# A change to a kernel

A Trainium2 kernel in Tile for eight cores. Each change is traced through the code before it is run; then its result is given, and at the end why.

## The inputs

From the reference program:

~~~python
kernel_name = 'mk_sandwich_d1_jaxref_r8_8b7ca4'
~~~

The reference program's inputs, by name, type and shape, before any split over the cores:

~~~text
L0_attn_x: bfloat16 [8, 512, 128]
L0_attn_w_qkv: bfloat16 [192, 128]
L0_attn_w_proj: bfloat16 [128, 128]
L0_attn_q_gain: bfloat16 [16]
L0_ffn_centroids: bfloat16 [8, 128]
L0_ffn_ln_g: bfloat16 [8, 128]
L0_ffn_ln_b: bfloat16 [8, 128]
L0_ffn_W1: bfloat16 [8, 128, 512]
L0_ffn_b1: bfloat16 [8, 512]
L0_ffn_W2: bfloat16 [8, 512, 128]
L0_ffn_b2: bfloat16 [8, 128]
~~~

## The kernel

This version passes the check below.

~~~python
import math
import numpy as np
from concourse import mybir
F32 = mybir.dt.float32
BF16 = mybir.dt.bfloat16
F16 = mybir.dt.float16
ALU = mybir.AluOpType
AF = mybir.ActivationFunctionType
AX = mybir.AxisListType
EPS32 = float(np.finfo(np.float32).eps)
LN_EPS = 1e-5
SHIFT = 8.0
SQ8 = math.sqrt(8.0)
CLIP_BF = 9.9837779998779297e-09
ACT_E = (2, 5)
def input_shard_spec():
    return {"L0_attn_x": (("core_a", "core_b", "hbm"), None, None)}
def _rope_tables():
    inv = (1.0 / np.float32(10000.0) ** (np.arange(0, 8, 2, dtype=np.float32) / np.float32(8))).astype(np.float32)
    fr = np.outer(np.arange(512, dtype=np.float32), inv).astype(np.float32)
    c, s = np.cos(fr), np.sin(fr)
    t = np.concatenate([c, c, s, -s], axis=1).astype(np.float32)
    return np.ascontiguousarray(t.reshape(4, 128, 16).transpose(1, 0, 2).reshape(128, 64))
def kernel(tc, ins, outs):
    nc = tc.nc
    x_d = ins["L0_attn_x"]
    wqkv_d, wproj_d, gain_d = ins["L0_attn_w_qkv"], ins["L0_attn_w_proj"], ins["L0_attn_q_gain"]
    cent_d, lng_d, lnb_d = ins["L0_ffn_centroids"], ins["L0_ffn_ln_g"], ins["L0_ffn_ln_b"]
    w1_d, b1_d, w2_d, b2_d = ins["L0_ffn_W1"], ins["L0_ffn_b1"], ins["L0_ffn_W2"], ins["L0_ffn_b2"]
    out = outs[0]
    rope_d = nc.inline_tensor(_rope_tables(), name="rope_tab")
    import contextlib
    with contextlib.ExitStack() as st:
        cp = st.enter_context(tc.sbuf_pool(name="const", bufs=1))
        wk = st.enter_context(tc.sbuf_pool(name="work", bufs=2))
        pp = st.enter_context(tc.sbuf_pool(name="probs", bufs=8))
        hp = st.enter_context(tc.sbuf_pool(name="hpool", bufs=4))
        ps_s = st.enter_context(tc.psum_pool(name="ps_s", bufs=3))
        ps_w = st.enter_context(tc.psum_pool(name="ps_w", bufs=4))
        ps_o = st.enter_context(tc.psum_pool(name="ps_o", bufs=1))
        def wtile(shape, dt, name):
            return ps_w.tile(shape, dt, tag="w", name=name)
        nc.scalar.preload_act_table_set("natural_log_exp_and_others")
        wq = cp.tile([96, 2, 128], BF16, name="wq")
        nc.sync.dma_start(out=wq[:], in_=wqkv_d[:, :].rearrange("(a p) d -> p a d", p=96))
        x_sb = cp.tile([128, 4, 128], BF16, name="x_sb")
        nc.scalar.dma_start(out=x_sb[:], in_=x_d[0, :, :].rearrange("(c p) d -> p c d", p=128))
        rope = cp.tile([128, 4, 16], F32, name="rope")
        nc.sync.dma_start(out=rope[:].rearrange("p c d -> p (c d)"), in_=rope_d[:, :])
        gain = cp.tile([128, 16], BF16, name="gain")
        nc.sync.dma_start(out=gain[:], in_=gain_d[:].partition_broadcast(128))
        w1 = cp.tile([128, 8, 512], BF16, name="w1")
        w2 = cp.tile([128, 8, 4, 128], BF16, name="w2")
        small = cp.tile([8, 7, 128], BF16, name="small")
        nc.sync.dma_start(out=small[:, 1, :], in_=lng_d[:, :])
        nc.sync.dma_start(out=w1[:, 0:4, :], in_=w1_d[0:4, :, :].rearrange("e d f -> d e f"))
        wp = cp.tile([128, 128], BF16, name="wp")
        nc.sync.dma_start(out=wp[:], in_=wproj_d[:, :])
        nc.sync.dma_start(out=w1[:, 4:8, :], in_=w1_d[4:8, :, :].rearrange("e d f -> d e f"))
        nc.sync.dma_start(out=small[:, 0, :], in_=cent_d[:, :])
        nc.sync.dma_start(out=small[:, 2, :], in_=lnb_d[:, :])
        nc.sync.dma_start(out=small[:, 3:7, :].rearrange("p a d -> p (a d)"), in_=b1_d[:, :])
        b2r = cp.tile([8, 128], BF16, name="b2r")
        nc.sync.dma_start(out=b2r[:], in_=b2_d[:, :])
        for hf in range(2):
            es = slice(hf * 4, hf * 4 + 4)
            nc.sync.dma_start(out=w2[:, es, :, :], in_=w2_d[es, :, :].rearrange("e (p j) d -> p e j d", j=4))
        onesf = cp.tile([128, 128], F16, name="onesf")
        nc.gpsimd.memset(onesf[:], 1.0)
        ident = cp.tile([128, 128], F16, name="ident")
        nc.gpsimd.affine_select(out=ident[:], in_=onesf[:], pattern=[[1, 128]], compare_op=ALU.is_equal,
                                fill=0.0, base=0, channel_multiplier=-1)
        identb = cp.tile([128, 128], BF16, name="identb")
        nc.gpsimd.tensor_copy(identb[:], ident[:])
        qkpad = cp.tile([128, 4, 5, 4, 32], F16, name="qkpad")
        nc.gpsimd.memset(qkpad[:, 0, :, :, :], 1.0)
        vaug = cp.tile([128, 4, 4, 9], F16, name="vaug")
        nc.gpsimd.memset(vaug[:], 1.0)
        nc.gpsimd.memset(qkpad[:, 1:4, :, :, :], 1.0)
        nhalf = cp.tile([128, 2], F32, name="nhalf")
        nc.gpsimd.memset(nhalf[:], -0.5)
        desc = cp.tile([128, 8], F32, name="desc")
        nc.gpsimd.iota(desc[:], pattern=[[-1, 8]], base=8, channel_multiplier=0, allow_small_or_imprecise_dtypes=True)
        def ternary(wv, np_, ng, name, dt):
            shp = [np_, ng, 64]
            ss = wk.tile([np_, ng], F32, name=name + "ss")
            nc.vector.tensor_reduce(out=ss[:], in_=wv, axis=AX.X, op=ALU.add, apply_absolute_value=True)
            sc = wk.tile([np_, ng], BF16, name=name + "sc")
            nc.vector.tensor_scalar(out=sc[:], in0=ss[:], scalar1=1.0 / 64, scalar2=CLIP_BF, op0=ALU.mult, op1=ALU.max)
            th = wk.tile([np_, ng], F32, name=name + "th")
            nc.vector.tensor_scalar(out=th[:], in0=sc[:], scalar1=0.5 + 2.0 ** -9, scalar2=None, op0=ALU.mult)
            thb = th[:].unsqueeze(2).to_broadcast(shp)
            a = wk.tile(shp, BF16, name=name + "a")
            b = wk.tile(shp, BF16, name=name + "b")
            nc.vector.scalar_tensor_tensor(out=a[:], in0=wv, scalar=1.0, in1=thb, op0=ALU.mult, op1=ALU.is_gt)
            nc.vector.scalar_tensor_tensor(out=b[:], in0=wv, scalar=-1.0, in1=thb, op0=ALU.mult, op1=ALU.is_gt)
            nc.vector.tensor_tensor(out=a[:], in0=a[:], in1=b[:], op=ALU.subtract)
            nc.vector.tensor_tensor(out=a[:], in0=a[:], in1=sc[:].unsqueeze(2).to_broadcast(shp), op=ALU.mult)
            nc.vector.tensor_tensor(out=b[:], in0=a[:], in1=wv, op=ALU.subtract)
            wt = wk.tile(shp, dt, name=name + "wt")
            nc.vector.tensor_tensor(out=wt[:], in0=wv, in1=b[:], op=ALU.add)
            return wt
        wqt = ternary(wq[:].rearrange("p a (g k) -> p (a g) k", k=64), 96, 4, "tq", BF16)
        wT = cp.tile([128, 352], BF16, name="wT")
        pt = wtile([128, 2, 96], BF16, "pt_wq")
        for a in range(2):
            nc.tensor.transpose(pt[:, a, :], wqt[:, 2 * a:2 * a + 2, :].rearrange("p g k -> p (g k)"), identb[:96, :96])
        ptf = pt[:].rearrange("p a k -> p (a k)")
        nc.vector.tensor_copy(wT[:, 0:160], ptf[:, 0:160])
        ph4 = ptf[:, 0:160].rearrange("p (h t d) -> p h t d", t=2, d=4)
        wsw = wT[:, 160:320].rearrange("p (h t d) -> p h t d", t=2, d=4)
        nc.scalar.copy(wsw[:, :, 0, :], ph4[:, :, 1, :])
        nc.vector.tensor_copy(wsw[:, :, 1, :], ph4[:, :, 0, :])
        nc.scalar.copy(wT[:, 320:352], ptf[:, 160:192])
        mv = cp.tile([128, 4, 2], F32, name="mv")
        for c in range(4):
            bs = wk.tile([128, 6], F32, name="bs")
            nc.vector.bn_stats(out=bs[:], in_=x_sb[:, c, :])
            nc.vector.bn_aggr(out=mv[:, c, :], in_=bs[:])
        vare = cp.tile([128, 4], F32, name="vare")
        nc.vector.tensor_scalar(out=vare[:], in0=mv[:, :, 1], scalar1=LN_EPS, scalar2=None, op0=ALU.add)
        rstd = cp.tile([128, 4], F32, name="rstd")
        nc.scalar.activation(rstd[:], vare[:], AF.Ln)
        nc.scalar.activation(rstd[:], rstd[:], AF.Exp, scale=-0.5)
        nmr = cp.tile([128, 4], F32, name="nmr")
        nc.vector.scalar_tensor_tensor(out=nmr[:], in0=mv[:, :, 0], scalar=-1.0, in1=rstd[:], op0=ALU.mult, op1=ALU.mult)
        epsc = cp.tile([128, 1], F32, name="epsc")
        nc.gpsimd.memset(epsc[:], EPS32)
        gb = cp.tile([128, 20], F32, name="gb")
        nc.gpsimd.memset(gb[:, 16:20], 1.0)
        nc.vector.tensor_scalar(out=gb[:, 0:16], in0=gain[:], scalar1=1.0 / SQ8, scalar2=None, op0=ALU.mult)
        aug = cp.tile([128, 16], F32, name="aug")
        nc.vector.scalar_tensor_tensor(out=aug[:], in0=gain[:], scalar=-1.0, in1=gain[:], op0=ALU.mult, op1=ALU.max)
        augs = cp.tile([128, 4, 4], F16, name="augs")
        nc.vector.tensor_scalar(out=augs[:], in0=aug[:].rearrange("p (r g) -> p g r", g=4), scalar1=-SQ8, scalar2=SHIFT, op0=ALU.mult, op1=ALU.add)
        for c in range(4):
            nc.gpsimd.tensor_copy(qkpad[:, c, 0:4, :, 8], augs[:])
        xl = cp.tile([128, 4, 128], F16, name="xl")
        xT = cp.tile([128, 4, 128], F16, name="xT")
        qkT = cp.tile([128, 5, 512], F16, name="qkT")
        for c in range(4):
            nc.scalar.activation(xl[:, c, :], x_sb[:, c, :], AF.Identity, scale=rstd[:, c:c + 1], bias=nmr[:, c:c + 1])
            px = wtile([128, 128], F16, "px")
            nc.tensor.transpose(px[:], xl[:, c, :], ident[:])
            nc.vector.tensor_copy(xT[:, c, :], px[:])
        def prep(c):
            pq = wtile([128, 352], F32, "pq")
            nc.tensor.matmul(pq[:], lhsT=xT[:, c, :], rhs=wT[:], start=True, stop=True)
            qk3 = pq[:, 0:160].rearrange("p (h d) -> p h d", d=8)
            qs3 = pq[:, 160:320].rearrange("p (h d) -> p h d", d=8)
            sq = wk.tile([128, 20, 8], F32, name="sq")
            nc.scalar.activation(sq[:], qk3, AF.Square)
            ssq = wk.tile([128, 20], F32, name="ssq")
            nc.vector.tensor_reduce(out=ssq[:], in_=sq[:], axis=AX.X, op=ALU.add)
            R = wk.tile([128, 20], F32, name="R")
            nc.scalar.activation(R[:], ssq[:], AF.Ln, scale=0.125, bias=epsc[:])
            nc.scalar.activation(R[:], R[:], AF.Exp, scale=-0.5)
            tA = wk.tile([128, 20, 8], F32, name="tA")
            tB = wk.tile([128, 20, 8], F32, name="tB")
            nc.vector.tensor_tensor(out=tA[:], in0=qk3, in1=rope[:, c, 0:8].unsqueeze(1).to_broadcast([128, 20, 8]), op=ALU.mult)
            nc.vector.tensor_tensor(out=tB[:], in0=qs3, in1=rope[:, c, 8:16].unsqueeze(1).to_broadcast([128, 20, 8]), op=ALU.mult)
            nc.vector.tensor_tensor(out=tA[:], in0=tA[:], in1=tB[:], op=ALU.add)
            nc.vector.tensor_tensor(out=R[:], in0=R[:], in1=gb[:], op=ALU.mult)
            nc.vector.tensor_tensor(out=qkpad[:, c, 0:4, :, 0:8].rearrange("p g r d -> p r g d"),
                                    in0=tA[:, 0:16, :].rearrange("p (r g) d -> p r g d", g=4),
                                    in1=R[:, 0:16].rearrange("p (r g) -> p r g", g=4).unsqueeze(3).to_broadcast([128, 4, 4, 8]), op=ALU.mult)
            nc.vector.tensor_tensor(out=qkpad[:, c, 4, :, 0:8], in0=tA[:, 16:20, :],
                                    in1=R[:, 16:20].unsqueeze(2).to_broadcast([128, 4, 8]), op=ALU.mult)
            nc.scalar.copy(vaug[:, c, :, 0:8], pq[:, 320:352].rearrange("p (h d) -> p h d", d=8))
            pk = wtile([128, 5, 128], F16, "pk")
            for g in range(5):
                nc.tensor.transpose(pk[:, g, :], qkpad[:, c, g, :, :].rearrange("p r d -> p (r d)"), ident[:])
            nc.vector.tensor_copy(qkT[:, :, c * 128:(c + 1) * 128], pk[:])
        def attn(c):
            po = ps_o.tile([128, 16, 9], F32, name="po")
            first = True
            for kb in range(c + 1):
                for r in range(4):
                    s = ps_s.tile([128, 4, 128], F32, tag="s", name="s")
                    nc.tensor.matmul(s[:], lhsT=qkT[32 * r:32 * r + 9, 4, kb * 128:(kb + 1) * 128],
                                     rhs=qkT[32 * r:32 * r + 9, 0:4, c * 128:(c + 1) * 128], start=True, stop=True)
                    P = pp.tile([128, 4, 128], F16, tag="P", name="P")
                    nc.scalar.activation(P[:], s[:], AF.Exp)
                    if kb == c:
                        nc.gpsimd.affine_select(out=P[:], in_=P[:], pattern=[[0, 4], [1, 128]], compare_op=ALU.is_ge,
                                                fill=0.0, base=0, channel_multiplier=-1)
                    for g in range(4):
                        h = 4 * r + g
                        nc.tensor.matmul(po[:, h, :], lhsT=P[:, g, :], rhs=vaug[:, kb, r, :],
                                         start=first, stop=(kb == c), skip_group_check=True)
                        first = False
            return po
        small_T = cp.tile([128, 7, 8], BF16, name="small_T")
        w1g = cp.tile([128, 8, 512], BF16, name="w1g")
        lngT = cp.tile([128, 8], F32, name="lngT")
        b1p = cp.tile([128, 8, 4], BF16, name="b1p")
        negb = cp.tile([128, 8, 4], F32, name="negb")
        wpT = cp.tile([128, 128], BF16, name="wpT")
        b2s = cp.tile([128, 128], BF16, name="b2s")
        esel = cp.tile([128, 8, 128], BF16, name="esel")
        b1rows = cp.tile([128, 128], BF16, name="b1rows")
        ind = cp.tile([128, len(ACT_E), 4, 128], BF16, name="ind")
        bm = cp.tile([128, 8, 4, 8], BF16, name="bm")
        dve_e = [e for e in range(8) if e not in ACT_E]
        def prep_moe_a():
            p1 = wtile([128, 8], BF16, "p_g")
            nc.tensor.transpose(p1[:], small[:, 1, :], identb[:8, :8])
            nc.vector.tensor_copy(lngT[:], p1[:])
            for e in range(8):
                eng = nc.gpsimd if e % 2 else nc.vector
                eng.tensor_scalar(out=w1g[:, e, :], in0=w1[:, e, :], scalar1=lngT[:, e:e + 1], scalar2=None, op0=ALU.mult)
            nc.gpsimd.memset(ind[:], 1.0)
            for i, e in enumerate(ACT_E):
                nc.gpsimd.affine_select(out=ind[:, i, :, :], in_=ind[:, i, :, :], pattern=[[-1, 4], [0, 128]], compare_op=ALU.is_equal,
                                        fill=0.0, base=-4 * e, channel_multiplier=1)
            nc.gpsimd.memset(esel[:], 1.0)
            nc.gpsimd.affine_select(out=esel[:], in_=esel[:], pattern=[[-1, 8], [0, 128]], compare_op=ALU.is_equal,
                                    fill=0.0, base=0, channel_multiplier=1)
            nc.gpsimd.memset(b1rows[:], 0.0)
            nc.gpsimd.memset(b2s[:], 0.0)
            nc.gpsimd.memset(bm[:], 0.0)
        def prep_moe_b():
            wpt = ternary(wp[:].rearrange("p (g k) -> p g k", k=64), 128, 2, "tp", BF16)
            p0 = wtile([128, 128], BF16, "p_wp")
            nc.tensor.transpose(p0[:], wpt[:].rearrange("p g k -> p (g k)"), identb[:])
            nc.vector.tensor_copy(wpT[:], p0[:])
            p1 = wtile([128, 7, 8], BF16, "p_sm")
            for i in (0, 2):
                nc.tensor.transpose(p1[:, i, :], small[:, i, :], identb[:8, :8])
            b1v = small[:, 3:7, :].rearrange("e a d -> e (a d)").rearrange("e (p j) -> e j p", j=4)
            for j in range(4):
                nc.tensor.transpose(p1[:, 3 + j, :], b1v[:, j, :], identb[:8, :8])
            nc.vector.tensor_copy(small_T[:, 0, :], p1[:, 0, :])
            nc.vector.tensor_copy(small_T[:, 2:7, :], p1[:, 2:7, :])
            p2 = wtile([128, 8, 4], F32, "p_b1")
            for e in range(8):
                for j in range(4):
                    nc.tensor.matmul(p2[:, e, j:j + 1], lhsT=w1[:, e, :].rearrange("p (f j) -> p j f", j=4)[:, j, :],
                                     rhs=small_T[:, 2, e:e + 1], start=True, stop=True)
            nc.vector.tensor_tensor(out=b1p[:], in0=p2[:], in1=small_T[:, 3:7, :].rearrange("p j e -> p e j"), op=ALU.add)
            nc.gpsimd.tensor_scalar(out=negb[:], in0=b1p[:], scalar1=-1.0, scalar2=None, op0=ALU.mult)
            p3 = wtile([32, 128], BF16, "p_b1r")
            nc.tensor.transpose(p3[:], b1p[:].rearrange("p e j -> p (e j)"), identb[:])
            nc.vector.tensor_copy(b1rows[0:32, :], p3[:])
            for e in dve_e:
                nc.gpsimd.tensor_copy(bm[:, e, :, e], b1p[:, e, :])
            p4 = wtile([8, 128], F32, "p_b2")
            n = 0
            for e in dve_e:
                for j in range(4):
                    n += 1
                    nc.tensor.matmul(p4[:], lhsT=bm[:, e, j, :], rhs=w2[:, e, j, :], start=(n == 1), stop=(n == 4 * len(dve_e)))
            nc.vector.tensor_tensor(out=b2s[0:8, :], in0=p4[:], in1=b2r[:], op=ALU.add)
        x1t = cp.tile([128, 4, 128], F32, name="x1t")
        ob = cp.tile([128, 4, 128], BF16, name="ob")
        def ln_stats(src, name):
            bs = wk.tile([128, 6], F32, name=name + "b")
            nc.vector.bn_stats(out=bs[:], in_=src)
            m = wk.tile([128, 2], F32, name=name + "m")
            nc.vector.bn_aggr(out=m[:], in_=bs[:])
            return m
        def rsq(out_, in_, n, act):
            if act:
                nc.scalar.activation(out_, in_, AF.Ln)
                nc.scalar.activation(out_, out_, AF.Exp, scale=-0.5)
            else:
                nc.gpsimd.tensor_tensor(out=out_, in0=in_, in1=nhalf[:, 0:n], op=ALU.pow)
        def fin(c, po):
            last = c == 3
            rs = wk.tile([128, 16], F32, name="rs")
            nc.vector.reciprocal(rs[:], po[:, :, 8])
            y = wk.tile([128, 16, 8], F16, name="y")
            nc.vector.tensor_tensor(out=y[:], in0=po[:, :, 0:8], in1=rs[:].unsqueeze(2).to_broadcast([128, 16, 8]), op=ALU.mult)
            yf = y[:].rearrange("p h d -> p (h d)")
            junk = wk.tile([128, 128], F16, name="junk")
            ysq = wk.tile([128, 1], F32, name="ysq")
            nc.scalar.activation(junk[:], yf, AF.Square, accum_out=ysq[:])
            eb = wk.tile([128, 1], F32, name="eb")
            nc.gpsimd.tensor_scalar(out=eb[:], in0=ysq[:], scalar1=LN_EPS / 128, scalar2=LN_EPS * EPS32, op0=ALU.mult, op1=ALU.add)
            pyT = wtile([128, 128], F16, "pyT")
            nc.tensor.transpose(pyT[:], yf, ident[:])
            yT = wk.tile([128, 128], F16, name="yT")
            nc.vector.tensor_copy(yT[:], pyT[:])
            pa = wtile([128, 128], F32, "pa")
            nc.tensor.matmul(pa[:], lhsT=yT[:], rhs=wpT[:], start=True, stop=True)
            m = ln_stats(pa[:], "la")
            va = wk.tile([128, 1], F32, name="va")
            nc.vector.tensor_tensor(out=va[:], in0=m[:, 1:2], in1=eb[:], op=ALU.add)
            r = wk.tile([128, 1], F32, name="ra")
            rsq(r[:], va[:], 1, last)
            t = wk.tile([128, 128], F32, name="ta")
            nc.vector.tensor_scalar(out=t[:], in0=pa[:], scalar1=m[:, 0:1], scalar2=r[:], op0=ALU.subtract, op1=ALU.mult)
            x1 = x1t[:, c, :]
            nc.vector.tensor_tensor(out=x1, in0=t[:], in1=x_sb[:, c, :], op=ALU.add)
            m2 = ln_stats(x1, "lb")
            ve = wk.tile([128, 2], F32, name="ve")
            nc.vector.tensor_scalar(out=ve[:, 0:1], in0=m2[:, 1:2], scalar1=1.0 + LN_EPS, scalar2=LN_EPS * LN_EPS, op0=ALU.mult, op1=ALU.add)
            nc.gpsimd.tensor_scalar(out=ve[:, 1:2], in0=m2[:, 1:2], scalar1=LN_EPS, scalar2=None, op0=ALU.add)
            r2 = wk.tile([128, 2], F32, name="r2")
            rsq(r2[:, 0:1], ve[:, 0:1], 1, last)
            rsq(r2[:, 1:2], ve[:, 1:2], 1, last)
            zz = wk.tile([128, 128], F16, name="zz")
            nc.vector.tensor_scalar(out=zz[:], in0=x1, scalar1=m2[:, 0:1], scalar2=r2[:, 0:1], op0=ALU.subtract, op1=ALU.mult)
            z = wk.tile([128, 128], F32, name="z")
            nc.gpsimd.tensor_scalar(out=z[:], in0=x1, scalar1=m2[:, 0:1], scalar2=r2[:, 1:2], op0=ALU.subtract, op1=ALU.mult)
            pz = wtile([128, 128], F16, "pz")
            nc.tensor.transpose(pz[:], zz[:], ident[:])
            zT = wk.tile([128, 128], F16, name="zT")
            nc.vector.tensor_copy(zT[:], pz[:])
            pl = wtile([128, 8], F32, "pl")
            nc.tensor.matmul(pl[:], lhsT=zT[:], rhs=small_T[:, 0, :], start=True, stop=True)
            mx = wk.tile([128, 2], F32, name="mx")
            nc.vector.tensor_reduce(out=mx[:, 0:1], in_=pl[:], axis=AX.X, op=ALU.max)
            eq = wk.tile([128, 8], F32, name="eq")
            nc.vector.scalar_tensor_tensor(out=eq[:], in0=pl[:], scalar=mx[:, 0:1], in1=desc[:], op0=ALU.is_equal, op1=ALU.mult)
            nc.vector.tensor_reduce(out=mx[:, 1:2], in_=eq[:], axis=AX.X, op=ALU.max)
            oh = wk.tile([128, 8], F32, name="oh")
            nc.vector.tensor_scalar(out=oh[:], in0=eq[:], scalar1=mx[:, 1:2], scalar2=None, op0=ALU.is_equal)
            return zT, oh, z
        def moe(c, zT, oh, z):
            last = c == 3
            acc = wk.tile([128, 128], F32, name="acc")
            hs = {}
            def up(e):
                ph = wtile([128, 4, 128], F32, "ph")
                on_act = e in ACT_E
                if on_act:
                    nc.tensor.matmul(ph[:], lhsT=b1rows[:], rhs=ind[:, ACT_E.index(e), :, :], start=True, stop=False, skip_group_check=True)
                w1v = w1g[:, e, :].rearrange("p (f j) -> p j f", j=4)
                for j in range(4):
                    nc.tensor.matmul(ph[:, j, :], lhsT=w1v[:, j, :], rhs=zT[:], start=not on_act, stop=True, skip_group_check=True)
                h = hp.tile([128, 4, 128], BF16, name="h")
                if on_act:
                    nc.scalar.activation(h[:], ph[:], AF.Relu)
                else:
                    nc.vector.tensor_tensor(out=h[:], in0=ph[:], in1=negb[:, e, :].unsqueeze(2).to_broadcast([128, 4, 128]), op=ALU.max)
                hs[e] = h
            def down(e):
                h = hs[e]
                py = wtile([128, 128], F32, "py")
                nc.tensor.matmul(py[:], lhsT=esel[:, e, :], rhs=b2s[:], start=True, stop=False)
                for j in range(4):
                    nc.tensor.matmul(py[:], lhsT=h[:, j, :], rhs=w2[:, e, j, :], start=False, stop=(j == 3))
                nc.vector.scalar_tensor_tensor(out=acc[:], in0=py[:], scalar=oh[:, e:e + 1], in1=(z if e == 0 else acc)[:], op0=ALU.mult, op1=ALU.add)
            up(0)
            for e in range(8):
                if e < 7:
                    up(e + 1)
                down(e)
            m = ln_stats(acc[:], "lo")
            v = wk.tile([128, 1], F32, name="vo")
            nc.vector.tensor_scalar(out=v[:], in0=m[:, 1:2], scalar1=LN_EPS, scalar2=None, op0=ALU.add)
            rsq(v[:], v[:], 1, last)
            t = wk.tile([128, 128], F32, name="to")
            nc.vector.tensor_scalar(out=t[:], in0=acc[:], scalar1=m[:, 0:1], scalar2=v[:], op0=ALU.subtract, op1=ALU.mult)
            (nc.vector if last else nc.gpsimd).tensor_tensor(out=ob[:, c, :], in0=t[:], in1=x1t[:, c, :], op=ALU.add)
        pos = []
        prep(0)
        pos.append(attn(0))
        prep(1)
        pos.append(attn(1))
        prep_moe_a()
        prep_moe_b()
        prep(2)
        pos.append(attn(2))
        prep(3)
        pos.append(attn(3))
        for c in range(4):
            moe(c, *fin(c, pos[c]))
        every = cp.tile([128, 8, 512], BF16, name="every")
        with tc.collective(replica_groups=[list(range(8))], shared_outs=[every[:]], sems=1) as cc:
            (recv,) = cc.sems
            inc = cc.remote_dma_broadcast_einops(every[:], ob[:].rearrange("p c d -> p (c d)"), remote_sem=recv, repeat="R p f -> S p R f")
            cc.wait_inc(recv, inc, acquire=[every[:]])
        for c in range(4):
            nc.sync.dma_start(out=out[:, c * 128:(c + 1) * 128, :].rearrange("b p d -> p b d"),
                              in_=every[:].rearrange("p b (c d) -> p b c d", c=4)[:, :, c, :])
~~~

## The check

Each version is built for the chip and then run in the instruction-level simulator with its race detector on. The run must end, and the outputs must be finite and agree with the reference within bounds. A version can fail by a data race, a semaphore race, a deadlock, NaN or inf, wrong values, a read of memory that it has not written, or a refusal by the build. The simulator fills memory that was never written with NaN and refuses most reads of bytes that still belong to an earlier tile. Tile gives a tile its slot at its first write; tiles of one tag take their slots in the order in which the code first writes them, while other ready work may be reordered; a deadlock over slots is found when the kernel is built.

## Change 1, to the kernel above

~~~diff
--- before.py
+++ after.py
@@ -1,3 +1,4 @@
+import contextlib
 import math
 import numpy as np
 from concourse import mybir
@@ -12,7 +13,8 @@
 SHIFT = 8.0
 SQ8 = math.sqrt(8.0)
 CLIP_BF = 9.9837779998779297e-09
-ACT_E = (2, 5)
+BIG = 1.0e30
+ACT_E = ((3, 6), (3, 6), (1, 3, 5, 7), (1, 3, 5, 7))
 def input_shard_spec():
     return {"L0_attn_x": (("core_a", "core_b", "hbm"), None, None)}
 def _rope_tables():
@@ -29,58 +31,71 @@
     w1_d, b1_d, w2_d, b2_d = ins["L0_ffn_W1"], ins["L0_ffn_b1"], ins["L0_ffn_W2"], ins["L0_ffn_b2"]
     out = outs[0]
     rope_d = nc.inline_tensor(_rope_tables(), name="rope_tab")
-    import contextlib
     with contextlib.ExitStack() as st:
+        st.enter_context(tc.block(name="main", schedule_with_timeline_sim=True))
         cp = st.enter_context(tc.sbuf_pool(name="const", bufs=1))
         wk = st.enter_context(tc.sbuf_pool(name="work", bufs=2))
-        pp = st.enter_context(tc.sbuf_pool(name="probs", bufs=8))
+        pp = st.enter_context(tc.sbuf_pool(name="probs", bufs=10))
         hp = st.enter_context(tc.sbuf_pool(name="hpool", bufs=4))
-        ps_s = st.enter_context(tc.psum_pool(name="ps_s", bufs=3))
-        ps_w = st.enter_context(tc.psum_pool(name="ps_w", bufs=4))
+        ps_s = st.enter_context(tc.psum_pool(name="ps_s", bufs=2))
+        ps_w = st.enter_context(tc.psum_pool(name="ps_w", bufs=2))
+        ps_h = st.enter_context(tc.psum_pool(name="ps_h", bufs=2))
         ps_o = st.enter_context(tc.psum_pool(name="ps_o", bufs=1))
+        ps_y = st.enter_context(tc.psum_pool(name="ps_y", bufs=1))
         def wtile(shape, dt, name):
             return ps_w.tile(shape, dt, tag="w", name=name)
         nc.scalar.preload_act_table_set("natural_log_exp_and_others")
         wq = cp.tile([96, 2, 128], BF16, name="wq")
         nc.sync.dma_start(out=wq[:], in_=wqkv_d[:, :].rearrange("(a p) d -> p a d", p=96))
         x_sb = cp.tile([128, 4, 128], BF16, name="x_sb")
-        nc.scalar.dma_start(out=x_sb[:], in_=x_d[0, :, :].rearrange("(c p) d -> p c d", p=128))
+        nc.gpsimd.dma_start(out=x_sb[:], in_=x_d[0, :, :].rearrange("(c p) d -> p c d", p=128))
         rope = cp.tile([128, 4, 16], F32, name="rope")
         nc.sync.dma_start(out=rope[:].rearrange("p c d -> p (c d)"), in_=rope_d[:, :])
         gain = cp.tile([128, 16], BF16, name="gain")
         nc.sync.dma_start(out=gain[:], in_=gain_d[:].partition_broadcast(128))
+        wp = cp.tile([128, 128], BF16, name="wp")
+        nc.sync.dma_start(out=wp[:], in_=wproj_d[:, :])
+        small = cp.tile([8, 3, 128], BF16, name="small")
+        nc.sync.dma_start(out=small[:, 1, :], in_=lng_d[:, :])
+        nc.sync.dma_start(out=small[:, 2, :], in_=lnb_d[:, :])
+        nc.sync.dma_start(out=small[:, 0, :], in_=cent_d[:, :])
         w1 = cp.tile([128, 8, 512], BF16, name="w1")
         w2 = cp.tile([128, 8, 4, 128], BF16, name="w2")
-        small = cp.tile([8, 7, 128], BF16, name="small")
-        nc.sync.dma_start(out=small[:, 1, :], in_=lng_d[:, :])
-        nc.sync.dma_start(out=w1[:, 0:4, :], in_=w1_d[0:4, :, :].rearrange("e d f -> d e f"))
-        wp = cp.tile([128, 128], BF16, name="wp")
-        nc.sync.dma_start(out=wp[:], in_=wproj_d[:, :])
-        nc.sync.dma_start(out=w1[:, 4:8, :], in_=w1_d[4:8, :, :].rearrange("e d f -> d e f"))
-        nc.sync.dma_start(out=small[:, 0, :], in_=cent_d[:, :])
-        nc.sync.dma_start(out=small[:, 2, :], in_=lnb_d[:, :])
-        nc.sync.dma_start(out=small[:, 3:7, :].rearrange("p a d -> p (a d)"), in_=b1_d[:, :])
-        b2r = cp.tile([8, 128], BF16, name="b2r")
-        nc.sync.dma_start(out=b2r[:], in_=b2_d[:, :])
+        for hf in range(2):
+            nc.sync.dma_start(out=w1[:, hf * 4:hf * 4 + 4, :], in_=w1_d[hf * 4:hf * 4 + 4, :, :].rearrange("e d f -> d e f"))
+        b1r = cp.tile([8, 512], BF16, name="b1r")
+        nc.sync.dma_start(out=b1r[:], in_=b1_d[:, :])
+        b2p = cp.tile([128, 128], BF16, name="b2p")
+        nc.gpsimd.memset(b2p[:], 0.0)
+        nc.sync.dma_start(out=b2p[0:8, :], in_=b2_d[:, :])
         for hf in range(2):
             es = slice(hf * 4, hf * 4 + 4)
             nc.sync.dma_start(out=w2[:, es, :, :], in_=w2_d[es, :, :].rearrange("e (p j) d -> p e j d", j=4))
         onesf = cp.tile([128, 128], F16, name="onesf")
-        nc.gpsimd.memset(onesf[:], 1.0)
+        nc.vector.memset(onesf[:], 1.0)
+        qkpad = cp.tile([128, 4, 5, 4, 32], F16, name="qkpad")
+        nc.vector.memset(qkpad[:], 1.0)
+        L4 = cp.tile([128, 8, 512], BF16, name="L4")
+        nc.vector.memset(L4[:], 0.0)
+        ohTp = cp.tile([128, 4, 128], BF16, name="ohTp")
+        nc.vector.memset(ohTp[:], 0.0)
         ident = cp.tile([128, 128], F16, name="ident")
         nc.gpsimd.affine_select(out=ident[:], in_=onesf[:], pattern=[[1, 128]], compare_op=ALU.is_equal,
                                 fill=0.0, base=0, channel_multiplier=-1)
         identb = cp.tile([128, 128], BF16, name="identb")
         nc.gpsimd.tensor_copy(identb[:], ident[:])
-        qkpad = cp.tile([128, 4, 5, 4, 32], F16, name="qkpad")
-        nc.gpsimd.memset(qkpad[:, 0, :, :, :], 1.0)
         vaug = cp.tile([128, 4, 4, 9], F16, name="vaug")
         nc.gpsimd.memset(vaug[:], 1.0)
-        nc.gpsimd.memset(qkpad[:, 1:4, :, :, :], 1.0)
+        epsc = cp.tile([128, 1], F32, name="epsc")
+        nc.gpsimd.memset(epsc[:], EPS32)
         nhalf = cp.tile([128, 2], F32, name="nhalf")
         nc.gpsimd.memset(nhalf[:], -0.5)
         desc = cp.tile([128, 8], F32, name="desc")
         nc.gpsimd.iota(desc[:], pattern=[[-1, 8]], base=8, channel_multiplier=0, allow_small_or_imprecise_dtypes=True)
+        lnbx = cp.tile([128, 8 * 9], BF16, name="lnbx")
+        nc.gpsimd.memset(lnbx[:], 0.0)
+        gb = cp.tile([128, 20], F32, name="gb")
+        nc.gpsimd.memset(gb[:, 16:20], 1.0)
         def ternary(wv, np_, ng, name, dt):
             shp = [np_, ng, 64]
             ss = wk.tile([np_, ng], F32, name=name + "ss")
@@ -109,9 +124,9 @@
         nc.vector.tensor_copy(wT[:, 0:160], ptf[:, 0:160])
         ph4 = ptf[:, 0:160].rearrange("p (h t d) -> p h t d", t=2, d=4)
         wsw = wT[:, 160:320].rearrange("p (h t d) -> p h t d", t=2, d=4)
-        nc.scalar.copy(wsw[:, :, 0, :], ph4[:, :, 1, :])
+        nc.vector.tensor_copy(wsw[:, :, 0, :], ph4[:, :, 1, :])
         nc.vector.tensor_copy(wsw[:, :, 1, :], ph4[:, :, 0, :])
-        nc.scalar.copy(wT[:, 320:352], ptf[:, 160:192])
+        nc.vector.tensor_copy(wT[:, 320:352], ptf[:, 160:192])
         mv = cp.tile([128, 4, 2], F32, name="mv")
         for c in range(4):
             bs = wk.tile([128, 6], F32, name="bs")
@@ -124,10 +139,6 @@
         nc.scalar.activation(rstd[:], rstd[:], AF.Exp, scale=-0.5)
         nmr = cp.tile([128, 4], F32, name="nmr")
         nc.vector.scalar_tensor_tensor(out=nmr[:], in0=mv[:, :, 0], scalar=-1.0, in1=rstd[:], op0=ALU.mult, op1=ALU.mult)
-        epsc = cp.tile([128, 1], F32, name="epsc")
-        nc.gpsimd.memset(epsc[:], EPS32)
-        gb = cp.tile([128, 20], F32, name="gb")
-        nc.gpsimd.memset(gb[:, 16:20], 1.0)
         nc.vector.tensor_scalar(out=gb[:, 0:16], in0=gain[:], scalar1=1.0 / SQ8, scalar2=None, op0=ALU.mult)
         aug = cp.tile([128, 16], F32, name="aug")
         nc.vector.scalar_tensor_tensor(out=aug[:], in0=gain[:], scalar=-1.0, in1=gain[:], op0=ALU.mult, op1=ALU.max)
@@ -138,26 +149,25 @@
         xl = cp.tile([128, 4, 128], F16, name="xl")
         xT = cp.tile([128, 4, 128], F16, name="xT")
         qkT = cp.tile([128, 5, 512], F16, name="qkT")
-        for c in range(4):
+        def prep(c):
             nc.scalar.activation(xl[:, c, :], x_sb[:, c, :], AF.Identity, scale=rstd[:, c:c + 1], bias=nmr[:, c:c + 1])
             px = wtile([128, 128], F16, "px")
             nc.tensor.transpose(px[:], xl[:, c, :], ident[:])
             nc.vector.tensor_copy(xT[:, c, :], px[:])
-        def prep(c):
             pq = wtile([128, 352], F32, "pq")
             nc.tensor.matmul(pq[:], lhsT=xT[:, c, :], rhs=wT[:], start=True, stop=True)
             qk3 = pq[:, 0:160].rearrange("p (h d) -> p h d", d=8)
             qs3 = pq[:, 160:320].rearrange("p (h d) -> p h d", d=8)
             sq = wk.tile([128, 20, 8], F32, name="sq")
             nc.scalar.activation(sq[:], qk3, AF.Square)
+            tA = wk.tile([128, 20, 8], F32, name="tA")
+            tB = wk.tile([128, 20, 8], F32, name="tB")
+            nc.vector.tensor_tensor(out=tA[:], in0=qk3, in1=rope[:, c, 0:8].unsqueeze(1).to_broadcast([128, 20, 8]), op=ALU.mult)
             ssq = wk.tile([128, 20], F32, name="ssq")
             nc.vector.tensor_reduce(out=ssq[:], in_=sq[:], axis=AX.X, op=ALU.add)
             R = wk.tile([128, 20], F32, name="R")
             nc.scalar.activation(R[:], ssq[:], AF.Ln, scale=0.125, bias=epsc[:])
             nc.scalar.activation(R[:], R[:], AF.Exp, scale=-0.5)
-            tA = wk.tile([128, 20, 8], F32, name="tA")
-            tB = wk.tile([128, 20, 8], F32, name="tB")
-            nc.vector.tensor_tensor(out=tA[:], in0=qk3, in1=rope[:, c, 0:8].unsqueeze(1).to_broadcast([128, 20, 8]), op=ALU.mult)
             nc.vector.tensor_tensor(out=tB[:], in0=qs3, in1=rope[:, c, 8:16].unsqueeze(1).to_broadcast([128, 20, 8]), op=ALU.mult)
             nc.vector.tensor_tensor(out=tA[:], in0=tA[:], in1=tB[:], op=ALU.add)
             nc.vector.tensor_tensor(out=R[:], in0=R[:], in1=gb[:], op=ALU.mult)
@@ -173,86 +183,62 @@
             nc.vector.tensor_copy(qkT[:, :, c * 128:(c + 1) * 128], pk[:])
         def attn(c):
             po = ps_o.tile([128, 16, 9], F32, name="po")
+            units = [(kb, r) for kb in [c] + list(range(c)) for r in range(4)]
+            Ps = {}
             first = True
-            for kb in range(c + 1):
-                for r in range(4):
-                    s = ps_s.tile([128, 4, 128], F32, tag="s", name="s")
-                    nc.tensor.matmul(s[:], lhsT=qkT[32 * r:32 * r + 9, 4, kb * 128:(kb + 1) * 128],
-                                     rhs=qkT[32 * r:32 * r + 9, 0:4, c * 128:(c + 1) * 128], start=True, stop=True)
-                    P = pp.tile([128, 4, 128], F16, tag="P", name="P")
-                    nc.scalar.activation(P[:], s[:], AF.Exp)
-                    if kb == c:
-                        nc.gpsimd.affine_select(out=P[:], in_=P[:], pattern=[[0, 4], [1, 128]], compare_op=ALU.is_ge,
-                                                fill=0.0, base=0, channel_multiplier=-1)
-                    for g in range(4):
-                        h = 4 * r + g
-                        nc.tensor.matmul(po[:, h, :], lhsT=P[:, g, :], rhs=vaug[:, kb, r, :],
-                                         start=first, stop=(kb == c), skip_group_check=True)
-                        first = False
+            for kb, r in units:
+                s = ps_s.tile([128, 4, 128], F32, tag="s", name="s")
+                nc.tensor.matmul(s[:], lhsT=qkT[32 * r:32 * r + 9, 4, kb * 128:(kb + 1) * 128],
+                                 rhs=qkT[32 * r:32 * r + 9, 0:4, c * 128:(c + 1) * 128], start=True, stop=True)
+                P = pp.tile([128, 4, 128], F16, tag="P", name="P")
+                nc.scalar.activation(P[:], s[:], AF.Exp)
+                if kb == c:
+                    nc.gpsimd.affine_select(out=P[:], in_=P[:], pattern=[[0, 4], [1, 128]], compare_op=ALU.is_ge,
+                                            fill=0.0, base=0, channel_multiplier=-1)
+                Ps[kb, r] = P
+            order = units[4:] + units[:4] if c else units
+            n = 0
+            for kb, r in order:
+                for g in range(4):
+                    h = 4 * r + g
+                    nc.tensor.matmul(po[:, h, :], lhsT=Ps[kb, r][:, g, :], rhs=vaug[:, kb, r, :],
+                                     start=first, stop=(kb == order[-1][0]), skip_group_check=True)
+                    first = False
             return po
-        small_T = cp.tile([128, 7, 8], BF16, name="small_T")
+        small_T = cp.tile([128, 3, 8], BF16, name="small_T")
         w1g = cp.tile([128, 8, 512], BF16, name="w1g")
         lngT = cp.tile([128, 8], F32, name="lngT")
-        b1p = cp.tile([128, 8, 4], BF16, name="b1p")
-        negb = cp.tile([128, 8, 4], F32, name="negb")
-        wpT = cp.tile([128, 128], BF16, name="wpT")
-        b2s = cp.tile([128, 128], BF16, name="b2s")
-        esel = cp.tile([128, 8, 128], BF16, name="esel")
-        b1rows = cp.tile([128, 128], BF16, name="b1rows")
-        ind = cp.tile([128, len(ACT_E), 4, 128], BF16, name="ind")
-        bm = cp.tile([128, 8, 4, 8], BF16, name="bm")
-        dve_e = [e for e in range(8) if e not in ACT_E]
-        def prep_moe_a():
-            p1 = wtile([128, 8], BF16, "p_g")
-            nc.tensor.transpose(p1[:], small[:, 1, :], identb[:8, :8])
-            nc.vector.tensor_copy(lngT[:], p1[:])
+        wpT = cp.tile([128, 128], F16, name="wpT")
+        b1f = cp.tile([8, 512], BF16, name="b1f")
+        def prep_proj():
+            wpt = ternary(wp[:].rearrange("p (g k) -> p g k", k=64), 128, 2, "tp", BF16)
+            p0 = wtile([128, 128], BF16, "p_wp")
+            nc.tensor.transpose(p0[:], wpt[:].rearrange("p g k -> p (g k)"), identb[:])
+            sm = wk.tile([128, 2], F32, name="wpm")
+            nc.vector.tensor_reduce(out=sm[:, 0:1], in_=p0[:], axis=AX.X, op=ALU.add)
+            nc.vector.tensor_scalar(out=sm[:, 1:2], in0=sm[:, 0:1], scalar1=-1.0 / 128, scalar2=None, op0=ALU.mult)
+            nc.vector.tensor_scalar(out=wpT[:], in0=p0[:], scalar1=sm[:, 1:2], scalar2=None, op0=ALU.add)
+        def prep_moe():
+            p1 = wtile([128, 3, 8], BF16, "p_g")
+            for i in range(3):
+                nc.tensor.transpose(p1[:, i, :], small[:, i, :], identb[:8, :8])
+            nc.vector.tensor_copy(small_T[:], p1[:])
+            nc.vector.tensor_copy(lngT[:], small_T[:, 1, :])
+            nc.gpsimd.tensor_copy(lnbx[:].rearrange("p (e x) -> p e x", x=9)[:, :, 0], small_T[:, 2, :])
             for e in range(8):
                 eng = nc.gpsimd if e % 2 else nc.vector
                 eng.tensor_scalar(out=w1g[:, e, :], in0=w1[:, e, :], scalar1=lngT[:, e:e + 1], scalar2=None, op0=ALU.mult)
-            nc.gpsimd.memset(ind[:], 1.0)
-            for i, e in enumerate(ACT_E):
-                nc.gpsimd.affine_select(out=ind[:, i, :, :], in_=ind[:, i, :, :], pattern=[[-1, 4], [0, 128]], compare_op=ALU.is_equal,
-                                        fill=0.0, base=-4 * e, channel_multiplier=1)
-            nc.gpsimd.memset(esel[:], 1.0)
-            nc.gpsimd.affine_select(out=esel[:], in_=esel[:], pattern=[[-1, 8], [0, 128]], compare_op=ALU.is_equal,
-                                    fill=0.0, base=0, channel_multiplier=1)
-            nc.gpsimd.memset(b1rows[:], 0.0)
-            nc.gpsimd.memset(b2s[:], 0.0)
-            nc.gpsimd.memset(bm[:], 0.0)
-        def prep_moe_b():
-            wpt = ternary(wp[:].rearrange("p (g k) -> p g k", k=64), 128, 2, "tp", BF16)
-            p0 = wtile([128, 128], BF16, "p_wp")
-            nc.tensor.transpose(p0[:], wpt[:].rearrange("p g k -> p (g k)"), identb[:])
-            nc.vector.tensor_copy(wpT[:], p0[:])
-            p1 = wtile([128, 7, 8], BF16, "p_sm")
-            for i in (0, 2):
-                nc.tensor.transpose(p1[:, i, :], small[:, i, :], identb[:8, :8])
-            b1v = small[:, 3:7, :].rearrange("e a d -> e (a d)").rearrange("e (p j) -> e j p", j=4)
-            for j in range(4):
-                nc.tensor.transpose(p1[:, 3 + j, :], b1v[:, j, :], identb[:8, :8])
-            nc.vector.tensor_copy(small_T[:, 0, :], p1[:, 0, :])
-            nc.vector.tensor_copy(small_T[:, 2:7, :], p1[:, 2:7, :])
-            p2 = wtile([128, 8, 4], F32, "p_b1")
+            p2 = wtile([8, 512], F32, "p_b1")
+            lx = lnbx[:, 0:64].rearrange("p (e x) -> p e x", x=8)
             for e in range(8):
-                for j in range(4):
-                    nc.tensor.matmul(p2[:, e, j:j + 1], lhsT=w1[:, e, :].rearrange("p (f j) -> p j f", j=4)[:, j, :],
-                                     rhs=small_T[:, 2, e:e + 1], start=True, stop=True)
-            nc.vector.tensor_tensor(out=b1p[:], in0=p2[:], in1=small_T[:, 3:7, :].rearrange("p j e -> p e j"), op=ALU.add)
-            nc.gpsimd.tensor_scalar(out=negb[:], in0=b1p[:], scalar1=-1.0, scalar2=None, op0=ALU.mult)
-            p3 = wtile([32, 128], BF16, "p_b1r")
-            nc.tensor.transpose(p3[:], b1p[:].rearrange("p e j -> p (e j)"), identb[:])
-            nc.vector.tensor_copy(b1rows[0:32, :], p3[:])
-            for e in dve_e:
-                nc.gpsimd.tensor_copy(bm[:, e, :, e], b1p[:, e, :])
-            p4 = wtile([8, 128], F32, "p_b2")
-            n = 0
-            for e in dve_e:
-                for j in range(4):
-                    n += 1
-                    nc.tensor.matmul(p4[:], lhsT=bm[:, e, j, :], rhs=w2[:, e, j, :], start=(n == 1), stop=(n == 4 * len(dve_e)))
-            nc.vector.tensor_tensor(out=b2s[0:8, :], in0=p4[:], in1=b2r[:], op=ALU.add)
+                nc.tensor.matmul(p2[:], lhsT=lx[:, e, :], rhs=w1[:, e, :], start=(e == 0), stop=(e == 7))
+            nc.vector.tensor_tensor(out=b1f[:], in0=p2[:], in1=b1r[:], op=ALU.add)
+            for q in range(4):
+                nc.gpsimd.affine_select(out=L4[0:8, 2 * q:2 * q + 2, :], in_=b1f[:].unsqueeze(1).to_broadcast([8, 2, 512]),
+                                        pattern=[[-1, 2], [0, 512]], compare_op=ALU.is_equal,
+                                        fill=-BIG, base=-2 * q, channel_multiplier=1)
         x1t = cp.tile([128, 4, 128], F32, name="x1t")
-        ob = cp.tile([128, 4, 128], BF16, name="ob")
+        r2t = cp.tile([128, 4, 2], F32, name="r2t")
         def ln_stats(src, name):
             bs = wk.tile([128, 6], F32, name=name + "b")
             nc.vector.bn_stats(out=bs[:], in_=src)
@@ -288,21 +274,16 @@
             nc.vector.tensor_tensor(out=va[:], in0=m[:, 1:2], in1=eb[:], op=ALU.add)
             r = wk.tile([128, 1], F32, name="ra")
             rsq(r[:], va[:], 1, last)
-            t = wk.tile([128, 128], F32, name="ta")
-            nc.vector.tensor_scalar(out=t[:], in0=pa[:], scalar1=m[:, 0:1], scalar2=r[:], op0=ALU.subtract, op1=ALU.mult)
             x1 = x1t[:, c, :]
-            nc.vector.tensor_tensor(out=x1, in0=t[:], in1=x_sb[:, c, :], op=ALU.add)
+            nc.vector.scalar_tensor_tensor(out=x1, in0=pa[:], scalar=r[:], in1=x_sb[:, c, :], op0=ALU.mult, op1=ALU.add)
             m2 = ln_stats(x1, "lb")
             ve = wk.tile([128, 2], F32, name="ve")
             nc.vector.tensor_scalar(out=ve[:, 0:1], in0=m2[:, 1:2], scalar1=1.0 + LN_EPS, scalar2=LN_EPS * LN_EPS, op0=ALU.mult, op1=ALU.add)
-            nc.gpsimd.tensor_scalar(out=ve[:, 1:2], in0=m2[:, 1:2], scalar1=LN_EPS, scalar2=None, op0=ALU.add)
-            r2 = wk.tile([128, 2], F32, name="r2")
-            rsq(r2[:, 0:1], ve[:, 0:1], 1, last)
-            rsq(r2[:, 1:2], ve[:, 1:2], 1, last)
+            nc.vector.tensor_scalar(out=ve[:, 1:2], in0=m2[:, 1:2], scalar1=LN_EPS, scalar2=None, op0=ALU.add)
+            r2 = r2t[:, c, :]
+            rsq(r2, ve[:], 2, last)
             zz = wk.tile([128, 128], F16, name="zz")
             nc.vector.tensor_scalar(out=zz[:], in0=x1, scalar1=m2[:, 0:1], scalar2=r2[:, 0:1], op0=ALU.subtract, op1=ALU.mult)
-            z = wk.tile([128, 128], F32, name="z")
-            nc.gpsimd.tensor_scalar(out=z[:], in0=x1, scalar1=m2[:, 0:1], scalar2=r2[:, 1:2], op0=ALU.subtract, op1=ALU.mult)
             pz = wtile([128, 128], F16, "pz")
             nc.tensor.transpose(pz[:], zz[:], ident[:])
             zT = wk.tile([128, 128], F16, name="zT")
@@ -314,64 +295,73 @@
             eq = wk.tile([128, 8], F32, name="eq")
             nc.vector.scalar_tensor_tensor(out=eq[:], in0=pl[:], scalar=mx[:, 0:1], in1=desc[:], op0=ALU.is_equal, op1=ALU.mult)
             nc.vector.tensor_reduce(out=mx[:, 1:2], in_=eq[:], axis=AX.X, op=ALU.max)
-            oh = wk.tile([128, 8], F32, name="oh")
+            oh = wk.tile([128, 8], BF16, name="oh")
             nc.vector.tensor_scalar(out=oh[:], in0=eq[:], scalar1=mx[:, 1:2], scalar2=None, op0=ALU.is_equal)
-            return zT, oh, z
-        def moe(c, zT, oh, z):
+            poh = wtile([8, 128], BF16, "poh")
+            nc.tensor.transpose(poh[:], oh[:], identb[:])
+            nc.vector.tensor_copy(ohTp[0:8, c, :], poh[:])
+            return zT
+        obs = [cp.tile([128, 128], BF16, name=f"ob{c}") for c in range(4)]
+        def moe(c, zT):
             last = c == 3
-            acc = wk.tile([128, 128], F32, name="acc")
+            py = ps_y.tile([128, 128], F32, name="py")
+            oT = ohTp[:, c, :]
             hs = {}
             def up(e):
-                ph = wtile([128, 4, 128], F32, "ph")
-                on_act = e in ACT_E
-                if on_act:
-                    nc.tensor.matmul(ph[:], lhsT=b1rows[:], rhs=ind[:, ACT_E.index(e), :, :], start=True, stop=False, skip_group_check=True)
+                ph = ps_h.tile([128, 4, 128], F32, tag="ph", name="ph")
                 w1v = w1g[:, e, :].rearrange("p (f j) -> p j f", j=4)
+                lv = L4[:, e, :].rearrange("p (f j) -> p j f", j=4)
                 for j in range(4):
-                    nc.tensor.matmul(ph[:, j, :], lhsT=w1v[:, j, :], rhs=zT[:], start=not on_act, stop=True, skip_group_check=True)
+                    nc.tensor.matmul(ph[:, j, :], lhsT=w1v[:, j, :], rhs=zT[:], start=(j == 0), stop=False, skip_group_check=True)
+                for j in range(4):
+                    nc.tensor.matmul(ph[:, j, :], lhsT=lv[:, j, :], rhs=oT, start=False, stop=True, skip_group_check=True)
                 h = hp.tile([128, 4, 128], BF16, name="h")
-                if on_act:
+                if e in ACT_E[c]:
                     nc.scalar.activation(h[:], ph[:], AF.Relu)
                 else:
-                    nc.vector.tensor_tensor(out=h[:], in0=ph[:], in1=negb[:, e, :].unsqueeze(2).to_broadcast([128, 4, 128]), op=ALU.max)
+                    nc.vector.tensor_scalar(out=h[:], in0=ph[:], scalar1=0.0, scalar2=None, op0=ALU.max)
                 hs[e] = h
             def down(e):
-                h = hs[e]
-                py = wtile([128, 128], F32, "py")
-                nc.tensor.matmul(py[:], lhsT=esel[:, e, :], rhs=b2s[:], start=True, stop=False)
                 for j in range(4):
-                    nc.tensor.matmul(py[:], lhsT=h[:, j, :], rhs=w2[:, e, j, :], start=False, stop=(j == 3))
-                nc.vector.scalar_tensor_tensor(out=acc[:], in0=py[:], scalar=oh[:, e:e + 1], in1=(z if e == 0 else acc)[:], op0=ALU.mult, op1=ALU.add)
+                    nc.tensor.matmul(py[:], lhsT=hs[e][:, j, :], rhs=w2[:, e, j, :], start=False, stop=(e == 7 and j == 3))
             up(0)
+            nc.tensor.matmul(py[:], lhsT=oT, rhs=b2p[:], start=True, stop=False)
             for e in range(8):
                 if e < 7:
                     up(e + 1)
                 down(e)
+            acc = wk.tile([128, 128], F32, name="acc")
+            nc.vector.scalar_tensor_tensor(out=acc[:], in0=x1t[:, c, :], scalar=r2t[:, c, 1:2], in1=py[:], op0=ALU.mult, op1=ALU.add)
             m = ln_stats(acc[:], "lo")
             v = wk.tile([128, 1], F32, name="vo")
             nc.vector.tensor_scalar(out=v[:], in0=m[:, 1:2], scalar1=LN_EPS, scalar2=None, op0=ALU.add)
             rsq(v[:], v[:], 1, last)
             t = wk.tile([128, 128], F32, name="to")
             nc.vector.tensor_scalar(out=t[:], in0=acc[:], scalar1=m[:, 0:1], scalar2=v[:], op0=ALU.subtract, op1=ALU.mult)
-            (nc.vector if last else nc.gpsimd).tensor_tensor(out=ob[:, c, :], in0=t[:], in1=x1t[:, c, :], op=ALU.add)
-        pos = []
+            (nc.vector if last else nc.gpsimd).tensor_tensor(out=obs[c][:], in0=t[:], in1=x1t[:, c, :], op=ALU.add)
+        zs = {}
         prep(0)
-        pos.append(attn(0))
+        po = attn(0)
         prep(1)
-        pos.append(attn(1))
-        prep_moe_a()
-        prep_moe_b()
+        prep_proj()
+        zs[0] = fin(0, po)
+        po = attn(1)
         prep(2)
-        pos.append(attn(2))
+        prep_moe()
+        zs[1] = fin(1, po)
+        po = attn(2)
         prep(3)
-        pos.append(attn(3))
+        moe(0, zs[0])
+        zs[2] = fin(2, po)
+        po = attn(3)
+        moe(1, zs[1])
+        zs[3] = fin(3, po)
+        moe(2, zs[2])
+        moe(3, zs[3])
+        every = [cp.tile([128, 8, 128], BF16, name=f"every{c}") for c in range(4)]
+        with tc.collective(replica_groups=[list(range(8))], shared_outs=[t[:] for t in every], sems=4) as cc:
+            for c in range(4):
+                inc = cc.remote_dma_broadcast_einops(every[c][:], obs[c][:], remote_sem=cc.sems[c], repeat="R p f -> S p R f")
+                cc.wait_inc(cc.sems[c], inc, acquire=[every[c][:]])
         for c in range(4):
-            moe(c, *fin(c, pos[c]))
-        every = cp.tile([128, 8, 512], BF16, name="every")
-        with tc.collective(replica_groups=[list(range(8))], shared_outs=[every[:]], sems=1) as cc:
-            (recv,) = cc.sems
-            inc = cc.remote_dma_broadcast_einops(every[:], ob[:].rearrange("p c d -> p (c d)"), remote_sem=recv, repeat="R p f -> S p R f")
-            cc.wait_inc(recv, inc, acquire=[every[:]])
-        for c in range(4):
-            nc.sync.dma_start(out=out[:, c * 128:(c + 1) * 128, :].rearrange("b p d -> p b d"),
-                              in_=every[:].rearrange("p b (c d) -> p b c d", c=4)[:, :, c, :])
+            nc.sync.dma_start(out=out[:, c * 128:(c + 1) * 128, :].rearrange("b p d -> p b d"), in_=every[c][:])
~~~

### Trace

1. Hunks in order.
 - `ACT_E` becomes a per-chunk tuple, `BIG` is added, and the contextlib import moves up.
 - A block with `schedule_with_timeline_sim=True` is entered. `probs` goes from 8 to 10 slots. PSUM pools become `ps_s` 2, `ps_w` 2, `ps_h` 2, `ps_o` 1, `ps_y` 1.
 - Loads are reordered. `small` shrinks to `[8, 3, 128]`; `b1r`, `b2p`, `L4`, `ohTp` and `lnbx` are new; `epsc` and `gb` move up.
 - Three scalar copies become vector copies. The `px` transpose moves into `prep`.
 - `attn` is split into a score loop over `units` and a value loop over `order`.
 - `prep_moe_a`/`prep_moe_b` become `prep_proj` and `prep_moe`; `wpT` is F16 with its mean taken off.
 - `fin` drops the mean subtraction, writes `r2t`, transposes `oh` into `ohTp` and returns only `zT`.
 - `moe` accumulates all experts in one `py`; outputs go to `obs[c]`.
 - The top-level order interleaves `prep`, `fin`, `attn` and `moe`. The collective uses four semaphores and four `every` tiles.

2. PSUM room: 2+2+2+1+1 = 8 tiles, each padded to one bank. The largest are `s` and `ph` at 4·128·4 = 2048 bytes and `p2` at 512·4 = 2048 bytes; `pq` is 1408. Eight banks exist, so the sum fits exactly.

3. Early constants: `b2p` is memset before the DMA into rows 0:8, and Tile orders that overlap. `L4` and `ohTp` are memset whole, so their rows 8:128 are zero before the later writes to 0:8. `gb[:, 16:20]` and `epsc` are set before `prep`. All these have writers under the names that are read.

4. Does the `lnbx` trick address the right columns? The write lands at flat 9e for e = 0..7: 0, 9, ..., 63. The read `lnbx[:, 0:64]` with x=8 gives block e = columns 8e..8e+7, and 9e = 8e + e, so column e of block e holds expert e's vector. For e=7 that is 56+7 = 63. Thus `p2` row e collects lnb·w1 for expert e, and the group runs from start at e=0 to stop at e=7.

5. `attn` slots, by hand for c=2: `units` has 12 entries, 0..3 with kb=2, 4..7 with kb=0, 8..11 with kb=1. `order` is 4..11, then 0..3. P tiles 0..9 fill ten slots. Tile 10 needs a free one: is it stuck behind P 0, whose value matmul is last? Unit 4's value matmul reads only P 4, which already has a slot, so that slot can go back. The scheduler allocates from a free pool, so tile 10 can take P 4's slot and tile 11 P 5's. For c=3, units 0..3 hold four slots and the other six circulate through 4..15. A rotating assignment would lock here, but a free pool does not.

6. Accumulation in `po`: `start=first` is true only on the first issued matmul of the bank, and later ones find cleared bits and overwrite, then add. The Trainium skill's PSUM page gives that as the working idiom for groups in disjoint columns of one bank. `po` for chunk c is read by `fin(c)` before `attn(c+1)` writes the single `ps_o` slot, in the new top-level order: `fin(0)` precedes `attn(1)`, `fin(1)` precedes `attn(2)`, `fin(2)` precedes `attn(3)`.

7. New order against producers. `fin` needs `wpT`, `small_T`, `x_sb`, `vaug` and `ohTp`. `prep_proj()` comes before `fin(0, po)`, so `wpT` is written. For `small_T`, the reader is a line the diff leaves alone: `nc.tensor.matmul(pl[:], lhsT=zT[:], rhs=small_T[:, 0, :], start=True, stop=True)`. Who writes `small_T`? The only writer now is `nc.vector.tensor_copy(small_T[:], p1[:])` inside `prep_moe`. The calls run: `prep(0)`, `attn(0)`, `prep(1)`, `prep_proj()`, `zs[0] = fin(0, po)`, `attn(1)`, `prep(2)`, `prep_moe()`.

8. Does anything write those bytes earlier? The tile is created as `small_T = cp.tile([128, 3, 8], BF16, name="small_T")` with no memset after it. `prep_proj` touches `wpT`, `sm` and `p0` only. In the earlier code every `fin` came after `prep_moe_b()`, whose copies filled `small_T[:, 0, :]`; that order is gone for chunk 0. Since Tile derives dependencies from traced order, the copy in `prep_moe` is at most a write after the read, and cannot feed it. At the `pl` matmul of chunk 0, `small_T` has no writer and, as a slot comes at the first write, not even a slot. That is a read of memory never written, on every schedule. If the simulator were to carry on, NaN would enter `pl` and the one-hot `oh`.

9. Could the same tile surface as a lock instead? The read would want a slot given only at the write, and the write follows the read. Which message the builder uses for a tile read before its first write is not shown in the printed lines; the underlying fault is the unwritten read.

10. Remaining places, briefly. `fin(1)` runs after `prep_moe`, so it is served. `zT` has two slots: `zs[0]` and `zs[1]` are both live until `moe(0)` reads the first, and `fin(2)` follows `moe(0)`; likewise `fin(3)` follows `moe(1)`.

11. `up` in `moe`: `start=(j == 0)` clears the bank, j=1..3 overwrite on clear bits, then the four `lv` matmuls add `L4` times the one-hot. Unselected experts get -1e30, finite, and the max with 0 gives 0. The selected expert gets its bias. `py` opens with the `b2p` matmul and closes at e=7, j=3.

12. Mean removal: `wpT` loses its mean along the output axis, so `pa` has zero mean up to rounding and the dropped `m[:, 0:1]` is consistent. GpSimd instructions added read `small_T`, `b1f` and `obs` operands in SBUF, none in PSUM. Each `every[c]` has its own semaphore and wait.

13. Weighing: the one certain fault is in step 8, met in `fin(0)` before any MoE work, independent of schedule. The slot arrangement of step 5 is a lesser doubt, and step 9 leaves a small share for a lock or a refusal. The forecast is failure by a read of `small_T` before anything has written it.

Verdict before the run: it reads memory that it has not written, or goes out of bounds (chance of passing: 3 in 100).

### Result

The version read memory that it had not written, or went out of bounds.

~~~text
concourse.bass_interp.WorkerFailure: Worker process crashed during simulation: 1 (exit code 1), 2 (exit code 1), 3 (exit code 1), 4 (exit code 1), 5 (exit code 1), 6 (exit code 1), 7 (exit code 1), 8 (exit code 1)
Worker 1 raised RuntimeError: Attempt to read data for sbuf tensor small_T_227 (id: 48) accessed memory that's uninitialized
(The other workers' errors are in this exception's `raised`, and on stderr.)
~~~

## Trying a fix

Steps 7 and 8 of the trace found this fault. The message's sbuf tensor `small_T_227`, raised by worker 1, is the `small_T` that `fin(0, po)` reads before `prep_moe()` fills it. Filling it in `prep_proj()` cures that and keeps the interleaved order.

~~~diff
--- before.py
+++ after.py
@@ -212,4 +212,8 @@
         b1f = cp.tile([8, 512], BF16, name="b1f")
         def prep_proj():
+            p1 = wtile([128, 3, 8], BF16, "p_g")
+            for i in range(3):
+                nc.tensor.transpose(p1[:, i, :], small[:, i, :], identb[:8, :8])
+            nc.vector.tensor_copy(small_T[:], p1[:])
             wpt = ternary(wp[:].rearrange("p (g k) -> p g k", k=64), 128, 2, "tp", BF16)
             p0 = wtile([128, 128], BF16, "p_wp")
@@ -220,8 +224,4 @@
             nc.vector.tensor_scalar(out=wpT[:], in0=p0[:], scalar1=sm[:, 1:2], scalar2=None, op0=ALU.add)
         def prep_moe():
-            p1 = wtile([128, 3, 8], BF16, "p_g")
-            for i in range(3):
-                nc.tensor.transpose(p1[:, i, :], small[:, i, :], identb[:8, :8])
-            nc.vector.tensor_copy(small_T[:], p1[:])
             nc.vector.tensor_copy(lngT[:], small_T[:, 1, :])
             nc.gpsimd.tensor_copy(lnbx[:].rearrange("p (e x) -> p e x", x=9)[:, :, 0], small_T[:, 2, :])
~~~

`prep_proj()` now writes all three rows of `small_T` before `fin(0, po)` reads row 0. `prep_moe()` still finds rows 1 and 2 written. No tile is added, so PSUM stays at eight banks, and `p_g` is released before two `w` slots can run short. `lngT`, `w1g` and `L4` have their first reader after `prep_moe()`. What remains is a fault hidden behind the crash, in the masked experts, the centred projection or the four broadcasts. Chance of passing: 85 in 100.

The patched version passed the check.

The pass confirms that filling `small_T` before `fin(0, po)` ends the unwritten read; the patched version was not run on a chip. The patch cures the fault and gives up only the later place of three transposes and one copy. A separate helper called before `fin(0, po)` would also serve. The forecast has `lngT` first read "after `prep_moe()`"; `prep_moe` itself reads it, as `scalar1=lngT[:, e:e + 1]`.

## Why change 1 failed

Tile draws dependencies from the traced order, so a copy traced after a read cannot feed it. In the passing kernel call order protected the router matmul: `prep_moe_b()` ran before every `fin`.

A chip would be harmed too, by the code's order: the matmul would multiply whatever bytes lay in SBUF, and chunk 0 would be routed by them. Not run on a chip.

The trace in hindsight. The forecast was right. Step 7 decided it by finding the single writer and listing the calls; step 8 closed it by ruling out any earlier write.

Step 9's doubt, a lock or a build message instead, is settled: the build went through and the simulator stopped at the read. Step 8's "not even a slot" is not what the message shows; it reports uninitialized memory and says nothing of a slot.

Step 5 rested on a reading of the slot pool; the patched version leaves `attn` alone and passes, so that doubt is settled.

Step 10 stands: `fin(2)` follows `moe(0)` and `fin(3)` follows `moe(1)`, so two `zT` slots are enough.

Some details of the trace are wrong, though none touches the verdict. Step 1 counts three scalar copies turned into vector copies; the diff shows two, into `wsw[:, :, 0, :]` and `wT[:, 320:352]`. Step 7 lists `vaug` and `ohTp` among the tiles that `fin` needs; `vaug` is read in `attn`, and `fin` only writes `ohTp`. Step 8 says that `prep_proj` touches only `wpT`, `sm` and `p0`; it also reads `wp` and `identb` and uses the scratch tiles of `ternary`. Step 8 also expects NaN in `oh`, which is unsupported, since `oh` is the output of an `is_equal` comparison. Step 12 says that GpSimd reads `obs`; the last add of `moe` writes `obs[c]` and reads `t` and `x1t`, which are also in SBUF.

To carry over. When a change moves a consumer earlier among helper calls, list for every tile it reads the helper that writes it, and check that this helper is called before the consumer's first call.
